# A change to a kernel

A Trainium2 kernel in raw Bass. Each change is traced through the code before it is run; then its result is given, and at the end why.

## The inputs

From the reference program:

~~~python
kernel_name = 'mk_vit_tower_cls_d1_tok_img1024_r4_d450f7'
~~~

The reference program's inputs, by name, type and shape:

~~~text
x: float32 [128, 3, 224, 224]
cls_tok: float32 [1, 1, 256]
L0_tok_W: float32 [256, 768]
L0_tok_b: float32 [256]
L0_attn_W_DQ: float32 [128, 16]
L0_attn_W_UQ: float32 [16, 128]
L0_attn_W_DKV: float32 [256, 16]
L0_attn_W_UKV: float32 [32, 256]
L0_attn_W_QR: float32 [64, 16]
L0_attn_W_KR: float32 [64, 16]
L0_attn_W_O: float32 [16, 16]
L0_attn_q_norm_w: float32 [16]
L0_attn_k_norm_w: float32 [16]
L0_ffn_cn_w1: float32 [256, 256]
L0_ffn_cn_b1: float32 [256]
L0_ffn_cn_w2: float32 [256, 128]
L0_ffn_cn_b2: float32 [128]
L0_ffn_cn_w3: float32 [128, 64]
L0_ffn_cn_b3: float32 [64]
L0_ffn_cn_w4: float32 [64, 1]
L0_ffn_cn_b4: float32 [1]
L0_ffn_gc_w1: float32 [256, 128]
L0_ffn_gc_b1: float32 [128]
L0_ffn_gc_w2: float32 [128, 64]
L0_ffn_gc_b2: float32 [64]
L0_ffn_gc_w3: float32 [64, 1]
L0_ffn_gc_b3: float32 [1]
L0_ffn_adaptive_range: float32 [1]
~~~

## The kernel

This version passes the check below. Parts that the changes do not touch are left out, as marked.

~~~python
from contextlib import ExitStack
import concourse.bass as bass
from concourse import mybir
F32 = mybir.dt.float32
BF16 = mybir.dt.bfloat16
F32R = mybir.dt.float32r
ALU = mybir.AluOpType
ACT = mybir.ActivationFunctionType
AX = mybir.AxisListType
P = 128
D = 256
FT = D // P
H = 16
HD = D // H
SLOT = 32
HG = H // 4
LN_EPS = 1e-5
RMS_EPS = 1.1920929e-07
NEG = -1e30
CYCLES = 3
LN_EXP_SET = 6
Q, K, V, R = range(4)
def build(nc, a, out):
    B, _, KT, NP = a["x"].shape
    T = NP + 1
    TS = [P, T - P]
    T1 = TS[1]
    TE = T + T % 2
    E1 = TE - P
    DL = a["wdq"].shape[0]
    NR = a["wqr"].shape[0]
# ... lines 32 to 34 left out
    h1_dram = nc.dram_tensor("h1_scratch", (B, T, D), F32, kind="Internal").ap()
    mx_dram = nc.dram_tensor("mx_scratch", (2, H, T), F32, kind="Internal").ap()
    ctx = ExitStack()
    with ctx:
        def sb(name, shape, dt=F32):
            return ctx.enter_context(nc.sbuf_tensor(name, shape, dt))
        def sem(name):
            return ctx.enter_context(nc.semaphore(name))
        ps = ctx.enter_context(nc.psum_tensor("ps", [P, 8, 512], F32))
        w_tok = sb("w_tok", [P, KT, D])
        tok_add = sb("tok_add", [P, 2, D])
        w_qkv = sb("w_qkv", [P, 4, 8, HD])
        wk_row = sb("wk_row", [P, HD])
        wq_row = sb("wq_row", [P, HD])
        ident = sb("ident", [P, P])
        ident_b = sb("ident_b", [P, P], BF16)
        ident_r = sb("ident_r", [P, P], F32R)
# ... lines 52 to 82 left out
        c_tf = sb("c_tf", [P, 1])
        c_gf = sb("c_gf", [P, 1])
        c_base = sb("c_base", [P, 1])
        xb = sb("xb", [P, 2, KT, T])
        h = sb("h", [P, 4, 2, D])
        h1 = sb("h1", [P, 2, 2, D])
        st = sb("st", [P, 2, 6])
# ... lines 90 to 109 left out
        with ExitStack() as first:
            def sb0(name, shape, dt=F32):
                return first.enter_context(nc.sbuf_tensor(name, shape, dt))
# ... lines 113 to 125 left out
        X = sb("X", [P, 2, 3, FT, N2])
# ... lines 127 to 138 left out
        SETS = ((0, 1, 2), (3, 4, 5))
        SBANK = (6, 7, 0, 1, 2, 3, 0, 1, 2, 3, 0, 1)
        W = (6, 7)
        KB, QB = (3, 4, 0, 5), (1, 2, 3, 4)
        HB = (4, 5)
        PB = ((4, 6), (7, 5))
        MB, CB = 0, (1, 2)
        s_w = sem("weights_loaded")
        s_blk = sem("qkv_blocks_loaded")
        s_cp = sem("pool_constants")
        s_cv = sem("dve_constants")
        s_k2 = sem("k2_spare_cleared")
        s_pw = sem("weight_products_ready")
        s_pwc = sem("weight_products_copied")
        x_loaded = [sem("x_loaded0"), sem("x_loaded1")]
        h1_stored = [sem("h1_stored0"), sem("h1_stored1")]
        tok_done = sem("tok_done")
        h_ready = sem("h_ready")
        bn_done = sem("bn_done")
        mv_ready = sem("mv_ready")
# ... lines 159 to 162 left out
        hnT_ready = sem("hnT_ready")
        qkv_done = sem("qkv_done")
        qkv_ready = sem("qkv_ready")
# ... lines 166 to 203 left out
        def two(name):
            return [sem(f"{name}_c{c}") for c in range(2)]
# ... lines 206 to 214 left out
        PAIRS = B // 4
        def pairs(eng, body):
            for i in range(PAIRS):
                body(i, i > 0, i < PAIRS - 1)
        def state(cyc):
            return 2 - cyc % 2 if cyc else 0
        block = ctx.enter_context(nc.Block())
        small_w = [
            (w_tok[:], a["w_tok"]),
            (tok_add[:, 0, :], a["tok_b"].partition_broadcast(P)),
            (tok_add[:, 1, :], a["tok_b"].partition_broadcast(P)),
            (wk_row[:], a["wk"].partition_broadcast(P)),
            (wq_row[:], a["wq"].partition_broadcast(P)),
            (wdq[:], a["wdq"]), (wuqT[:], a["wuqT"]), (wdkv[:], a["wdkv"]), (wukvT[:], a["wukvT"]),
            (wqr[:], a["wqr"]), (wkr[:], a["wkr"]), (woT[:], a["woT"]),
# ... lines 230 to 239 left out
            (gc_b2[:], a["gc_b2"].rearrange("(p o) -> p o", o=1)),
            (gc_b3[:, 0:1], a["gc_b3"].partition_broadcast(P)),
            (ar[:], a["ar"].partition_broadcast(P)),
        ]
        N_CV = 20
        N_W = 16 * (len(small_w) + 1)
        def images(eng, step):
            for n in range(-1, B + 3):
                step(n, n % 4)
        def there(m):
            return not isinstance(m, int) or 0 <= m < B
        def later(m, n):
            return not isinstance(m, int) or m >= n
        @block.sync
        def _(sp):
            for dst, src in small_w:
                sp.dma_start(dst, src).then_inc(s_w, 16)
            sp.wait_ge(s_w, N_W - 16)
            sp.dma_start(tok_add[0:1, 0, :], a["cls"]).then_inc(s_w, 16)
            def load_x(m, par):
                sp.dma_start(xb[:, par, :, 1:T], a["x"][m]).then_inc(x_loaded[par], 16)
            def store_h1(m, par):
                sp.wait_ge(h1_ready, m * 2 + 1)
                sp.dma_start(h1_dram[m, 0:P, :], h1[:, par, 0, :]).then_inc(h1_stored[par], 16)
                sp.wait_ge(h1_ready, m * 2 + 2)
                sp.dma_start(h1_dram[m, P:T, :], h1[0:T1, par, 1, :]).then_inc(h1_stored[par], 16)
            load_x(0, 0)
            load_x(1, 1)
            sp.wait_ge(s_cv, 1)
            sp.wait_ge(s_pwc, 5)
            for n in range(8):
                sp.dma_start(w_qkv[HD * n:HD * n + HD, :, n, :], small[:, :, :]).then_inc(s_blk, 16)
            sp.wait_ge(s_cv, N_CV)
            def pad(dst, src, pairs_, s):
                for c in range(2):
                    rows = slice(c * P // 2, c * P // 2 + P // 2)
                    sp.dma_start(dst[rows, c, pairs_, :].bitcast(F32), src[rows, pairs_, :].bitcast(F32)).then_inc(s, 16)
            def max_rows(m):
                sp.wait_ge(mxT_ready, m + 1)
                sp.dma_start(mx_dram[m % 2], mxT[:].bitcast(F32)).then_inc(mx_stored, 16)
                sp.wait_ge(mx_stored, m * 16 + 16)
                sp.wait_ge(qZ_loaded, m * 32 + 32)
                for c in range(2):
                    row = c * P // 2 + 3 * HD
                    sp.dma_start(qZ[row:row + 1, c, :, 0:T].bitcast(F32),
                                 mx_dram[m % 2:m % 2 + 1, c:H:2, :]).then_inc(mx_loaded, 16)
            def step(n, r):
                par = 1 - r % 2
                if there(n - 2):
                    max_rows(n - 2)
                if there(n - 3):
                    store_h1(n - 3, par)
                if there(n - 1):
                    for half in range(2):
                        sp.wait_ge(kT_ready, n * 4 + 2 * half - 2)
                        pad(kZ, kT[:, par], slice(4 * half, 4 * half + 4), kZ_loaded[half])
                    if there(n - 2):
                        sp.wait_ge(t_done, n * 12 - 12)
                    else:
                        sp.wait_ge(qT_ready, n * 4)
                    pad(qZ, qT, slice(0, H // 2), qZ_loaded)
                if there(n + 3):
                    sp.wait_ge(tok_done, n * 2 + 4)
                    load_x(n + 3, par)
            images(sp, step)
            for par in range(2):
                sp.wait_ge(h1_stored[par], 16 * B + 1)
            def load2(dst, i, c, s):
                for t in range(2):
                    src = h1_dram[:, t * P:t * P + TS[t], :].rearrange("(g n) p d -> g p n d", n=2)
                    sp.dma_start(dst[0:TS[t], c, t, :, :], src[i * 2 + c]).then_inc(s[c], 16)
# ... lines 311 to 313 left out
            def store_out(i, c):
                for t in range(2):
                    sp.wait_ge(y_ready[c], i * 2 + t + 1)
                    dst = out[:, t * P:t * P + TS[t], :].rearrange("(g n) p d -> g p n d", n=2)
                    sp.dma_start(dst[i * 2 + c], hk[0:TS[t], c, t, :, :]).then_inc(out_stored[c], 16)
            def next_hl(i):
                for c in range(2):
                    sp.wait_ge(hn2_ready[c], i * 4)
                    load2(hl, i, c, hl_loaded)
            def store_and_next_hk(i):
                for c in range(2):
                    store_out(i, c)
                    sp.wait_ge(out_stored[c], i * 32 + 32)
                    load2(hk, i + 1, c, hk_loaded)
# ... lines 328 to 338 left out
        def _(pool):
            g = nc.gpsimd
            g.memset(ident[:], 0.0).then_inc(s_cp, 1)
            g.memset(mask0[:], 0.0).then_inc(s_cp, 1)
            g.memset(mask1[:], 0.0).then_inc(s_cp, 1)
# ... lines 344 to 346 left out
            for par in range(2):
                g.memset(ve[:, par, :], 0.0).then_inc(h1_stored[par], 1)
            pool.wait_ge(s_cp, 6)
            g.affine_select(out=ident[:], in_=ident[:], compare_op=ALU.not_equal, fill=1.0, base=0,
# ... lines 351 to 357 left out
            def wait(semaphore, value):
                pool.wait_ge(semaphore, value).then_inc(pool_waits, 1)
            def norm(m, t):
                M = TS[t]
                n = m * 2 + t + 1
                wait(mv_ready, n)
                g.tensor_scalar(ve[:M, t, :], mv[:M, t, 1:2], LN_EPS, None, ALU.add).then_inc(ve_done, 1)
                pool.wait_ge(ve_done, n)
                g.tensor_tensor(rstd[:M, t, :], ve[:M, t, :], power[:M, 0:1], ALU.pow).then_inc(rstd_done, 1)
            def select(m, i):
                wait(e_done, m * 12 + 3 * i + 2)
                v = p0[:, i, :, 0:P]
                g.affine_select(out=v, in_=v, compare_op=ALU.is_ge, fill=0.0, base=0,
                                pattern=[[0, HG], [1, P]], channel_multiplier=-1).then_inc(m_done, 1)
                wait(e_done, m * 12 + 3 * i + 3)
                v = p1[:T1, i, :, :]
                g.affine_select(out=v, in_=v, compare_op=ALU.is_ge, fill=0.0, base=0,
                                pattern=[[0, HG], [1, T1]], channel_multiplier=-1).then_inc(m_done, 1)
            def k_weighted(m, r, t):
                M = TS[t]
                n = m * 2 + t + 1
                k = qkv[:M, r, t, K, :, 0:HD]
                wk = wk_row[:M, :].rearrange("p (o d) -> p o d", o=1).to_broadcast([M, H, HD])
                wait(qk_normed, n)
                g.tensor_tensor(k, k, wk, ALU.mult).then_inc(kw_done, 1)
                pool.wait_ge(kw_done, n)
                g.tensor_tensor(k, k, qkv[:M, r, t, R, :, 0:HD], ALU.add).then_inc(k_ready, 1)
            def k_low_part(m, r, t):
                M = TS[t]
                wait(k_high, m * 2 + t + 1)
                g.tensor_tensor(k2[:M, t, :, 2, :], qkv[:M, r, t, K, :, 0:HD], k2[:M, t, :, 0, :].bitcast(F32),
                                ALU.subtract).then_inc(k2_ready, 1)
            def q_low_part(m, r, t):
                M = TS[t]
                wait(q_high, m * 2 + t + 1)
                g.tensor_tensor(q2[:M, t, :, 1, :], qkv[:M, r, t, Q, :, 0:HD], q2[:M, t, :, 0, :].bitcast(F32),
                                ALU.subtract).then_inc(q2_ready, 1)
            def residual(m, r):
                for t in range(2):
                    M = TS[t]
                    pool.wait_ge(att_ready, m * 2 + t + 1)
                    if later(m, 2):
                        pool.wait_ge(h1_stored[r % 2], m * 16 - 16 * (r % 2) + 1)
                    g.tensor_tensor(h1[:M, r % 2, t, :], h[:M, r, t, :], att[:M, t, :], ALU.add)\
                     .then_inc(h1_ready, 1)
            def step(n, r):
                if there(n - 3):
                    residual(n - 3, (r + 1) % 4)
                if there(n):
                    k_weighted(n, r, 0)
                if there(n + 1):
                    norm(n + 1, 0)
                if there(n - 2):
                    select(n - 2, 0)
                    select(n - 2, 1)
                if there(n + 1):
                    norm(n + 1, 1)
                if there(n - 2):
                    select(n - 2, 2)
                    select(n - 2, 3)
                if there(n):
                    k_weighted(n, r, 1)
                    k_low_part(n, r, 0)
                    q_low_part(n, r, 0)
                    q_low_part(n, r, 1)
                    k_low_part(n, r, 1)
            pool.wait_ge(s_cv, N_CV)
            pool.wait_ge(s_w, N_W)
            images(pool, step)
            def norm2(i, c):
                wait(mv2_ready[c], i * 4 + 4)
                g.tensor_scalar(ve2[:, c, :], mv2[:, c, :, 1], LN_EPS, None, ALU.add).then_inc(ve2_done[c], 1)
                pool.wait_ge(ve2_done[c], i + 1)
                g.tensor_tensor(rstd2[:, c, :], ve2[:, c, :], power[:, 0:4], ALU.pow).then_inc(rstd2_done[c], 1)
# ... lines 432 to 435 left out
        def _(act):
            s = nc.scalar
            def copy(o, i_):
                return s.activation(o, i_, ACT.Copy)
            def exps(m, i):
                b0, b1, b2 = SETS[i % 2]
                for jj in range(2):
                    act.wait_ge(t_done, m * 12 + 3 * i + jj + 1)
                    s.activation(p0[:, i, 2 * jj:2 * jj + 2, :],
                                 ps[:, (b0, b1)[jj], 0:2 * TE].rearrange("p (a b) -> p a b", b=TE)[:, :, 0:T],
                                 ACT.Exp).then_inc(e_done, 1)
                act.wait_ge(t_done, m * 12 + 3 * i + 3)
                s.activation(p1[:T1, i, :, :], ps[:T1, b2, 0:4 * E1].rearrange("p (a b) -> p a b", b=E1)[:, :, 0:T1],
                             ACT.Exp).then_inc(e_done, 1)
            def hnT_copy(m, t):
                act.wait_ge(hnT_done, m * 2 + t + 1)
                a, b = t * P, t * P + TS[t]
                copy(hnT[:, :, a:b], ps[:, HB[t], 0:N2].rearrange("p (f n) -> p f n", f=FT)[:, :, a:b])\
                    .then_inc(hnT_ready, 1)
            def qkv_copy(m, r, t, g):
                M = TS[t]
                bank = ps[:M, PB[t][g], :]
                act.wait_ge(qkv_done, m * 4 + 2 * t + g + 1)
                s.activation(sq[:M, t].rearrange("p s (f g h) d -> p g (s f) (h d)", f=FT, g=2)[:, g],
                             bank[:, 0:D].rearrange("p (a e) -> p a e", a=4), ACT.Square).then_inc(sq_ready, 1)
                copy(qkv[:M, r, t, :, :, 0:HD].rearrange("p s (f g h) d -> p g (s f) h d", f=FT, g=2)[:, g],
                     bank.rearrange("p (a h d) -> p a h d", a=8, d=HD)).then_inc(qkv_ready, 1)
            def rms(m):
                act.wait_ge(ss_ready, m * 2 + 2)
                s.activation(ls[:], ss[:], ACT.Ln, bias=rms_eps[:, 0:1], scale=1.0 / HD).then_inc(ls_ready, 1)
                act.wait_ge(ls_ready, m + 1)
                s.activation(rs[:], ls[:], ACT.Exp, scale=-0.5).then_inc(rs_ready, 1)
            def q_high_part(m, r, t):
                M = TS[t]
                act.wait_ge(qk_normed, m * 2 + t + 1)
                x_ = qkv[:M, r, t, Q, :, 0:HD].rearrange("p h (o d) -> p h o d", o=1)
                copy(q2[:M, t, :, 0:3:2, :], x_.to_broadcast([M, H, 2, HD])).then_inc(q_high, 1)
            def ctx_copy(m, jj, done):
                act.wait_ge(pv_done, m * 2 + jj + 1)
                copy(ctxT[:, 2 * jj:2 * jj + 2, :], ps[:, W[jj], 0:N2].rearrange("p (a b) -> p a b", b=T))\
                    .then_inc(done, 1)
            def kT_copy(m, par, b):
                act.wait_ge(qk_transposed, m * 8 + b + 1)
                copy(kT[:, par, 2 * b:2 * b + 2, :], ps[:, KB[b], 0:2 * TE].rearrange("p (a b) -> p a b", b=TE))\
                    .then_inc(kT_ready, 1)
            def qT_copy(m, b):
                act.wait_ge(qk_transposed, m * 8 + 4 + b + 1)
                copy(qT[:, 2 * b:2 * b + 2, :], ps[:, QB[b], 0:2 * TE].rearrange("p (a b) -> p a b", b=TE))\
                    .then_inc(qT_ready, 1)
            def step(n, r):
                if there(n - 1):
                    kT_copy(n - 1, 1 - r % 2, 0)
                    kT_copy(n - 1, 1 - r % 2, 1)
                if there(n):
                    rms(n)
                if there(n - 1):
                    kT_copy(n - 1, 1 - r % 2, 2)
                    kT_copy(n - 1, 1 - r % 2, 3)
                if there(n - 1):
                    if there(n - 2):
                        act.wait_ge(qZ_loaded, n * 32 - 32)
                    qT_copy(n - 1, 0)
                    qT_copy(n - 1, 1)
                if there(n - 1):
                    qT_copy(n - 1, 2)
                    qT_copy(n - 1, 3)
                if there(n - 2):
                    for i in range(4):
                        exps(n - 2, i)
                if there(n + 1):
                    hnT_copy(n + 1, 0)
                if there(n):
                    q_high_part(n, r, 0)
                    q_high_part(n, r, 1)
                if there(n - 2):
                    ctx_copy(n - 2, 0, ctx0_ready)
                if there(n + 1):
                    hnT_copy(n + 1, 1)
                if there(n - 2):
                    ctx_copy(n - 2, 1, ctx1_ready)
                if there(n + 1):
                    for t in range(2):
                        for f in range(2):
                            qkv_copy(n + 1, (r + 1) % 4, t, f)
            s.add_instruction(mybir.InstLoadActFuncSet(name=nc.get_next_instruction_name(), ins=[], outs=[],
                                                       engine=s.engine, act_func_set_id=LN_EXP_SET))
            act.wait_ge(s_cv, N_CV)
            act.wait_ge(s_cp, 10)
            images(act, step)
            def x_copy(i, c):
                for f in range(FT):
                    act.wait_ge(x_done[c], i * 2 + f + 1)
                    copy(X[:, c, 0, f, :], ps[:, 4 * c + f, 0:N2]).then_inc(x_ready[c], 1)
            def gnet(i, c, l):
                act.wait_ge(g_done[c], i * 3 + l + 1)
                if l == 0:
                    s.activation(ga1[:, c, :], ps[:G1, 4 * c + 3, 0:2], ACT.Gelu, bias=gc_b1[:, 0:1],
                                 scale=1.0 / T).then_inc(g_ready[c], 1)
                elif l == 1:
                    s.activation(ga2[:, c, :], ps[:G2, 4 * c + 3, 0:2], ACT.Gelu, bias=gc_b2[:, 0:1])\
                     .then_inc(g_ready[c], 1)
                else:
                    s.activation(gth[:, c, :], ps[:, 4 * c + 3, 0:2], ACT.Tanh, bias=gc_b3[:, 1:2], scale=0.5)\
                     .then_inc(g_ready[c], 1)
# ... lines 540 to 595 left out
        def _(dve):
            v = nc.vector
            v.memset(w_qkv[:], 0.0).then_inc(s_cv, 1)
            v.memset(qkv[:], 0.0).then_inc(s_cv, 1)
            v.memset(xb[:, :, :, 0:1], 0.0).then_inc(s_cv, 1)
            v.memset(qZ[:].bitcast(F32), 0.0).then_inc(s_cv, 1)
            v.memset(kZ[:].bitcast(F32), 0.0).then_inc(s_cv, 1)
            v.memset(q2[:].bitcast(F32), 0.0).then_inc(s_cv, 1)
            v.memset(ss[:], 1.0).then_inc(s_cv, 1)
            v.memset(k2[:, :, :, 0:3, :].bitcast(F32), 0.0).then_inc(s_cv, 1)
            v.memset(k2[:, :, :, 3, :].bitcast(F32), 0.0).then_inc(s_k2, 1)
            dve.wait_ge(s_k2, 1)
            v.memset(k2[:, :, :, 3, 0:1].bitcast(F32), 1.0).then_inc(s_cv, 1)
            for b in W:
                v.memset(ps[:, b, :], 0.0).then_inc(s_cv, 1)
            dve.wait_ge(s_cv, 2)
            v.memset(qkv[:, :, :, V, :, HD:HD + 1].rearrange("p a t h o -> p (a t) h o"), 1.0).then_inc(s_cv, 1)
            dve.wait_ge(s_w, N_W)
            v.tensor_scalar(wq_row[:], wq_row[:], float(HD) ** -0.5, None, ALU.mult).then_inc(s_cv, 1)
            dve.wait_ge(s_cv, 13)
            v.tensor_tensor(wk_row[:], wk_row[:], wq_row[:], ALU.mult).then_inc(s_cv, 1)
            dve.wait_ge(s_cp, 10)
            v.memset(mv2[:], 1.0).then_inc(s_cv, 1)
            v.tensor_copy(ident_b[:], ident[:]).then_inc(s_cv, 1)
            v.tensor_copy(ident_r[:], ident[:]).then_inc(s_cv, 1)
            v.tensor_copy(cn_w4r[:], cn_w4[:, 0:1].to_broadcast([F3, P]))
            v.tensor_copy(gc_w3r[:], gc_w3[:, 0:1].to_broadcast([G2, P]))
            v.tensor_scalar(cn_b4[:, 1:2], cn_b4[:, 0:1], 0.5, None, ALU.mult)
            v.tensor_scalar(gc_b3[:, 1:2], gc_b3[:, 0:1], 0.5, None, ALU.mult)
            v.tensor_scalar(c_tf[:], sign[:], ar[:, 0:1], 0.3, ALU.mult, ALU.mult).then_inc(s_cv, 1)
            v.tensor_scalar(c_gf[:], sign[:], ar[:, 0:1], 0.7, ALU.mult, ALU.mult).then_inc(s_cv, 1)
            v.tensor_scalar(c_base[:], sign[:], 0.1, None, ALU.mult).then_inc(s_cv, 1)
            dve.wait_ge(s_pw, 4)
            v.tensor_copy(small[:, Q, :], ps[:HD, 0, 0:HD]).then_inc(s_pwc, 1)
# ... lines 630 to 633 left out
            v.tensor_copy(small[:, V, :], ps[:HD, 4, 0:HD]).then_inc(s_pwc, 1)
            def embed(m, par, t):
                M = TS[t]
                dve.wait_ge(tok_done, m * 2 + t + 1)
                if later(m, 4):
                    dve.wait_ge(h1_ready, m * 2 + t - 7)
                v.tensor_tensor(h[:M, par, t, :], ps[:M, W[t], 0:D], tok_add[:M, t, :], ALU.add)\
                 .then_inc(h_ready, 1)
            def stats(m, par, t):
                M = TS[t]
                n = m * 2 + t + 1
                dve.wait_ge(h_ready, n)
                v.bn_stats(st[:M, t, :], h[:M, par, t, :]).then_inc(bn_done, 1)
                dve.wait_ge(bn_done, n).then_inc(dve_waits, 1)
                v.bn_aggr(mv[:M, t, :], st[:M, t, :]).then_inc(mv_ready, 1)
            def hn_apply(m, par, t):
                M = TS[t]
                dve.wait_ge(rstd_done, m * 2 + t + 1)
                v.tensor_scalar(hn[:M, t, :], h[:M, par, t, :], mv[:M, t, 0:1], rstd[:M, t, :],
                                ALU.subtract, ALU.mult).then_inc(hn_ready, 1)
            def mxT_copy(m):
                dve.wait_ge(mx_transposed, m + 1)
                if m:
                    dve.wait_ge(mx_stored, m * 16)
                v.tensor_copy(mxT[:], ps[:H, MB, 0:T]).then_inc(mxT_ready, 1)
            def rms_sum(m, t):
                M = TS[t]
                dve.wait_ge(sq_ready, m * 4 + 2 * t + 2)
                v.tensor_reduce(ss[:M, t, :], sq[:M, t].rearrange("p s h d -> p (s h) d"), AX.X, ALU.add)\
                 .then_inc(ss_ready, 1)
            def rms_small(m):
                dve.wait_ge(ss_ready, m * 2 + 2)
                v.tensor_scalar(xh[:], ss[:], -0.5 / HD, -0.5 * RMS_EPS, ALU.mult, ALU.add).then_inc(xh_ready, 1)
                dve.wait_ge(rs_ready, m + 1)
                v.tensor_tensor(y2[:], rs[:], rs[:], ALU.mult).then_inc(y2_ready, 1)
                dve.wait_ge(xh_ready, m + 1)
                dve.wait_ge(y2_ready, m + 1)
                v.tensor_tensor(y2[:], y2[:], xh[:], ALU.mult).then_inc(y2x_ready, 1)
                dve.wait_ge(y2x_ready, m + 1)
                v.scalar_tensor_tensor(rms[:], y2[:], 1.5, rs[:], ALU.add, ALU.mult).then_inc(rms_ready, 1)
            def rms_mul(m, r_, t):
                M = TS[t]
                dve.wait_ge(rms_ready, m + 1)
                qk = qkv[:M, r_, t, Q:K + 1, :, 0:HD]
                r = rms[:M, t, :].rearrange("p (s h o) -> p s h o", s=2, o=1).to_broadcast([M, 2, H, HD])
                v.tensor_tensor(qk, qk, r, ALU.mult).then_inc(qk_normed, 1)
            def k_sum(m, r, t):
                M = TS[t]
                n = m * 2 + t + 1
                k = qkv[:M, r, t, K, :, 0:HD]
                dve.wait_ge(k_ready, n)
                if t == 0 and there(m - 1):
                    dve.wait_ge(qk_transposed, m * 8 - 4)
                k4 = k.rearrange("p h (o d) -> p h o d", o=1).to_broadcast([M, H, 2, HD])
                v.tensor_copy(k2[:M, t, :, 0:2, :], k4).then_inc(k_high, 1)
            def attend(m):
                for t in range(2):
                    M = TS[t]
                    c = ps[:M, CB[t], :].rearrange("p (h d) -> p h d", d=SLOT)
                    dve.wait_ge(ctx_transposed, m * 2 + t + 1)
                    v.reciprocal(rden[:M, t, :], c[:, :, HD]).then_inc(rden_done, 1)
                    dve.wait_ge(rden_done, m * 2 + t + 1)
                    if later(m, 1):
                        dve.wait_ge(h1_ready, m * 2 + t - 1)
                    r = rden[:M, t, :].rearrange("p (h o) -> p h o", o=1).to_broadcast([M, H, HD])
                    v.tensor_tensor(att[:M, t, :].rearrange("p (h d) -> p h d", d=HD), c[:, :, 0:HD], r,
                                    ALU.mult).then_inc(att_ready, 1)
            def maxima(m, i):
                n = m * 12 + 3 * i
                b0, b1, b2 = SBANK[3 * i:3 * i + 3]
                dve.wait_ge(s_done, n + 1)
                v.tensor_reduce(mx[:, 0, 4 * i:4 * i + 4], ps[:, b0, :].rearrange("p (a b) -> p a b", b=P),
                                AX.X, ALU.max, negate=True).then_inc(s_max, 1)
                for jj, b in enumerate((b1, b2)):
                    dve.wait_ge(s_done, n + 2 + jj)
                    v.tensor_reduce(mx[:T1, 1, 4 * i + 2 * jj:4 * i + 2 * jj + 2],
                                    ps[:T1, b, 0:2 * TE].rearrange("p (a b) -> p a b", b=TE),
                                    AX.X, ALU.max, negate=True).then_inc(s_max, 1)
            def step(n, r):
                xr = (r + 1) % 4
                if there(n):
                    rms_sum(n, 0)
                    rms_sum(n, 1)
                if there(n - 3):
                    attend(n - 3)
                if there(n):
                    rms_small(n)
                    rms_mul(n, r, 0)
                    rms_mul(n, r, 1)
                if there(n + 1):
                    embed(n + 1, xr, 0)
                    stats(n + 1, xr, 0)
                if there(n + 1):
                    hn_apply(n + 1, xr, 0)
                    embed(n + 1, xr, 1)
                    stats(n + 1, xr, 1)
                if there(n - 1):
                    maxima(n - 1, 0)
                if there(n + 1):
                    hn_apply(n + 1, xr, 1)
                if there(n - 1):
                    maxima(n - 1, 1)
                if there(n):
                    k_sum(n, r, 0)
                if there(n - 1):
                    maxima(n - 1, 2)
                if there(n):
                    k_sum(n, r, 1)
                if there(n - 1):
                    maxima(n - 1, 3)
                    mxT_copy(n - 1)
            images(dve, step)
            def stats2(i, c):
                dve.wait_ge(hl_loaded[c], i * 32 + 32)
                for k in range(4):
                    t, n = divmod(k, 2)
                    v.bn_stats(st2[:TS[t], c, k, :], hl[:TS[t], c, t, n, :]).then_inc(bn2_done[c], 1)
                dve.wait_ge(bn2_done[c], i * 4 + 4).then_inc(dve_waits, 1)
                for k in range(4):
                    M = TS[k // 2]
                    v.bn_aggr(mv2[:M, c, k, :], st2[:M, c, k, :]).then_inc(mv2_ready[c], 1)
            def apply2(i, c, first):
                dve.wait_ge(rstd2_done[c], i + 1)
                if not first:
                    dve.wait_ge(x_done[c], i * 2)
                for k in range(4):
                    t, n = divmod(k, 2)
                    M = TS[t]
                    v.tensor_scalar(hn2[:M, c, k, :], hl[:M, c, t, n, :], mv2[:M, c, k, 0:1],
                                    rstd2[:M, c, k:k + 1], ALU.subtract, ALU.mult).then_inc(hn2_ready[c], 1)
            def gsums(i, c):
                dve.wait_ge(x_ready[c], i * 2 + 2)
                v.tensor_reduce(gsum[:, c, :, :], X[:, c, 0, :, :].rearrange("p f (n t) -> p (f n) t", t=T), AX.X,
                                ALU.add).then_inc(gsum_ready[c], 1)
            def alphas(i, c):
                dve.wait_ge(g_ready[c], i * 3 + 3)
                v.tensor_scalar(alpha[:, c, :], gth[:, c, :], c_gf[:, 0:1], c_base[:, 0:1], ALU.mult, ALU.add)\
                 .then_inc(alpha_ready[c], 1)
            def update(i, c, cyc, first):
# ... lines 773 to 787 left out
                dve.wait_ge(u0_ready[c], n)
                v.tensor_tensor(new[:, 0, :], base[:, c, 0, :], u0[:, c, :], ALU.add).then_inc(x0_new[c], 1)
                v.scalar_tensor_tensor(u1[:, c, :], old[:, 0, :], c_tf[:, 0:1], th[:, c, :], ALU.mult, ALU.mult)\
                 .then_inc(u1_ready[c], 1)
# ... lines 792 to 794 left out
            def finish(i, c):
                dve.wait_ge(hk_loaded[c], i * 32 + 32)
                for t in range(2):
                    M = TS[t]
                    dve.wait_ge(y_done[c], i * 2 + t + 1)
                    y = hk[:M, c, t, :, :]
                    v.tensor_tensor(y, y, ps[:M, 4 * c + 2 + t, :].rearrange("p (n d) -> p n d", n=2), ALU.add)\
                     .then_inc(y_ready[c], 1)
# ... lines 803 to 838 left out
        def _(pe):
            t_ = nc.tensor
            pe.wait_ge(s_w, N_W)
            t_.matmul(ps[:HD, 0, 0:HD], wdq[:], wuqT[:], start=True, stop=True).then_inc(s_pw, 1)
            for c in range(2):
                mm = t_.matmul(ps[:HD, 1, 0:HD], wdkv[:, c, :], wukvT[:, c, 0:HD], start=c == 0, stop=c == 1)
# ... lines 845 to 847 left out
            mm.then_inc(s_pw, 1)
            t_.matmul(ps[:HD, 3, 0:HD], wkr[:], wqr[:], start=True, stop=True).then_inc(s_pw, 1)
            pe.wait_ge(s_pwc, 3)
            t_.matmul(ps[:HD, 4, 0:HD], a_v[:], woT[:], start=True, stop=True).then_inc(s_pw, 1)
            pe.wait_ge(s_cv, N_CV)
            pe.wait_ge(s_pwc, 5)
            pe.wait_ge(s_cp, 10)
            def tok(m, par, t, ks):
                M = TS[t]
                for k in ks:
                    mm = t_.matmul(ps[:M, W[t], 0:D], xb[:, par, k, t * P:t * P + M], w_tok[:, k, :],
                                   start=k == 0, stop=k == KT - 1)
                if KT - 1 in ks:
                    mm.then_inc(tok_done, 1)
            def mx_transpose(m):
                for t in range(2):
                    M = TS[t]
                    mm = t_.transpose(ps[:H, MB, t * P:t * P + M], mx[:M, t, :], ident[:M, :M])
                mm.then_inc(mx_transposed, 1)
            def hn_transpose(m, t):
                M = TS[t]
                pe.wait_ge(hn_ready, m * 2 + t + 1)
                for f in range(FT):
                    mm = t_.transpose(ps[:, HB[t], f * T + t * P:f * T + t * P + M],
                                      hn[:M, t, f * P:f * P + P], ident[:M, :M])
                mm.then_inc(hnT_done, 1)
            def project(m, t):
                M = TS[t]
                for f in range(FT):
                    for g in range(2):
                        rows = slice(g * P // 2, g * P // 2 + P // 2)
                        bank = ps[:M, PB[t][g], :].rearrange("p (s f e) -> p f s e", s=4, f=FT)
                        mm = t_.matmul(bank[:, f], hnT[rows, f, t * P:t * P + M],
                                       w_qkv[rows, :, 4 * g:4 * g + 4, :].rearrange("p s h d -> p s (h d)"),
                                       start=True, stop=True)
                        if f == FT - 1:
                            mm.then_inc(qkv_done, 1)
            def scoresT(m, par, i):
                n = m * 12 + 3 * i
                b0, b1, b2 = SETS[i % 2]
                def products(b, x_, j, keys, queries, last):
                    M, N = keys.stop - keys.start, queries.stop - queries.start
                    mm = t_.matmul(ps[:M, b, x_ * 2 * N:x_ * 2 * N + 2 * N].rearrange("p (a b) -> p a b", b=N),
                                   kT[:, par, j, keys], qZ[:, :, j, queries], start=x_ == 0, stop=last)
                    if last:
                        mm.then_inc(t_done, 1)
# ... lines 894 to 905 left out
            def pv(m, r, jj):
                pe.wait_ge(m_done, m * 8 + 4 * jj + 4)
                for j2 in range(2):
                    j = 2 * jj + j2
                    for i in range(4):
                        t_.matmul(ps[SLOT * i:SLOT * i + HD + 1, W[jj], j2 * T:j2 * T + T],
                                  qkv[:, r, 0, V, 4 * j + i, :], p0[:, j, i, :], start=True, stop=False,
                                  tile_position=(0, SLOT * i))
                    for i in range(4):
                        mm = t_.matmul(ps[SLOT * i:SLOT * i + HD + 1, W[jj], j2 * T + P:j2 * T + T],
                                       qkv[:T1, r, 1, V, 4 * j + i, :], p1[:T1, j, i, :], start=False, stop=True,
                                       tile_position=(0, SLOT * i))
                mm.then_inc(pv_done, 1)
            def qk_transpose(x2, banks, b):
                for j2 in range(2):
                    h = 2 * (2 * b + j2)
                    for t in range(2):
                        M = (P, E1)[t]
                        mm = t_.transpose(ps[:, banks[b], j2 * TE + t * P:j2 * TE + t * P + M].bitcast(F32R),
                                          x2[:M, t, h:h + 2, :, :].rearrange("p h s d -> p (h s d)"),
                                          ident_r[:M, :M])
                mm.then_inc(qk_transposed, 1)
            def ctx_transpose(m, t):
                M = TS[t]
                for j in range(4):
                    mm = t_.transpose(ps[:M, CB[t], j * P:j * P + P], ctxT[:, j, t * P:t * P + M], ident[:, :])
                mm.then_inc(ctx_transposed, 1)
            def scores(m, i):
                for u in range(3):
                    use = 3 * i + u
                    b = SBANK[use]
                    if use < 2 and there(m + 2):
                        pe.wait_ge(h_ready, m * 2 + 5 + use)
                    elif 2 <= use < 6 and there(m - 1):
                        pe.wait_ge(e_done, m * 12 + use - 7)
                    elif use >= 6:
                        pe.wait_ge(s_max, m * 12 + use - 3)
                    if u == 0:
                        for x_ in range(2):
# ... lines 945 to 949 left out
                    else:
                        j = 2 * i + u - 1
                        bank = ps[:T1, b, 0:2 * TE].rearrange("p (a b) -> p a b", b=TE)
                        t_.matmul(bank, qT[:, j, P:T], kZ[:, :, j, :], start=True, stop=False)
                        t_.matmul(bank[:, :, P:TE], ident_b[:T1, :T1], mask1[:T1], start=False, stop=True)\
                          .then_inc(s_done, 1)
            def step(n, r):
                m, o, x = n - 1, n - 2, n + 1
                xpar = 1 - r % 2
                def embed_part(t, part):
                    if there(x):
                        if part == 0:
                            if t == 0:
                                pe.wait_ge(x_loaded[xpar], x * 8 + 16 - 8 * xpar)
                            if there(n):
                                pe.wait_ge(qkv_ready, n * 4 + 2 + t)
                        tok(x, xpar, t, (2 * part, 2 * part + 1))
                if there(m):
                    pe.wait_ge(k2_ready, n * 2)
                    qk_transpose(k2, KB, 0)
                    if there(n):
                        pe.wait_ge(qkv_ready, n * 4 + 1)
                    qk_transpose(k2, KB, 1)
                embed_part(0, 0)
                if there(m):
# ... lines 975 to 977 left out
                    if there(n):
                        pe.wait_ge(qkv_ready, n * 4 + 4)
                    qk_transpose(k2, KB, 3)
                elif there(n):
                    pe.wait_ge(qkv_ready, n * 4 + 4)
                embed_part(0, 1)
                if there(n - 3):
# ... lines 985 to 1020 left out
                if there(o):
                    if there(m):
                        pe.wait_ge(s_max, n * 12 - 11)
                    elif there(x):
                        pe.wait_ge(h_ready, x * 2 + 1)
                    pv(o, (r + 2) % 4, 0)
                if there(x):
                    hn_transpose(x, 1)
                if there(o):
                    if there(m):
                        pe.wait_ge(s_max, n * 12 - 10)
                    elif there(x):
                        pe.wait_ge(h_ready, x * 2 + 2)
                    pv(o, (r + 2) % 4, 1)
                if there(m):
                    pe.wait_ge(kZ_loaded[1], n * 32)
                    scores(m, 2)
                if there(x):
                    if isinstance(n, int) and n == -1:
                        pe.wait_ge(s_blk, 128)
                    pe.wait_ge(hnT_ready, x * 2 + 1)
                    if there(o):
                        pe.wait_ge(ctx0_ready, n - 1)
                    project(x, 0)
# ... lines 1045 to 1060 left out
            def x_transpose(i, c):
                pe.wait_ge(hn2_ready[c], i * 4 + 4)
                for f in range(FT):
                    for k in range(4):
                        t, n = divmod(k, 2)
                        M = TS[t]
                        mm = t_.transpose(ps[:, 4 * c + f, n * T + t * P:n * T + t * P + M],
                                          hn2[:M, c, k, f * P:f * P + P], ident[:M, :M])
                    mm.then_inc(x_done[c], 1)
# ... lines 1070 to 1081 left out
            def layer(i, c, cyc, l, prev=True, nxt=True):
# ... lines 1083 to 1104 left out
                elif l == 2:
                    pe.wait_ge(l_ready[c], n + 3)
                    pe.wait_ge(g_ready[c], i * 3 + 6 if last and nxt and c else i * 3 + 4 if last and nxt else i * 3 + 3)
                    t_.matmul(ps[:F3, 4 * c + 3, 0:N2], cn_w3[:], a2[:, c, :], start=True, stop=True)\
                      .then_inc(l_done[c], 1)
# ... lines 1110 to 1113 left out
            def y_transpose(i, c, nxt):
# ... lines 1115 to 1118 left out
                for t in range(2):
                    M = TS[t]
# ... lines 1121 to 1166 left out
def kernel(**inputs):
    import numpy as np
    import concourse.bacc as bacc
    from concourse.bass_utils import run_bass_kernel_spmd
    def lay(name, prefix="L0_"):
        return np.asarray(inputs[prefix + name])
    x = np.asarray(inputs["x"])
    B, C, Hh, Ww = x.shape
    S = 16
    gh, gw = Hh // S, Ww // S
    KT = C * S * S // P
    patches = x.reshape(B, C, gh, S, gw, S).transpose(0, 1, 3, 5, 2, 4).reshape(B, KT, P, gh * gw)
    w = lay("tok_W")
    arrays = {
        "x": patches.transpose(0, 2, 1, 3),
        "cls": np.asarray(inputs["cls_tok"]).reshape(1, D),
        "w_tok": w.T.reshape(KT, P, D).transpose(1, 0, 2),
        "tok_b": lay("tok_b"),
        "wdq": lay("attn_W_DQ"), "wuqT": lay("attn_W_UQ").T,
        "wdkv": lay("attn_W_DKV").reshape(2, P, HD).transpose(1, 0, 2),
        "wukvT": lay("attn_W_UKV").T.reshape(2, P, 2 * HD).transpose(1, 0, 2),
        "wqr": lay("attn_W_QR"), "wkr": lay("attn_W_KR"), "woT": lay("attn_W_O").T,
        "wq": lay("attn_q_norm_w"), "wk": lay("attn_k_norm_w"), "ar": lay("ffn_adaptive_range"),
    }
    for n in ("cn_w1", "cn_b1", "cn_w2", "cn_b2", "cn_w3", "cn_b3", "cn_w4", "cn_b4",
# ... lines 1192 to 1196 left out
    for n, arr in arrays.items():
        arr = np.ascontiguousarray(arr)
        feeds[f"in_{n}"] = arr
        aps[n] = nc.dram_tensor(f"in_{n}", arr.shape, mybir.dt.from_np(arr.dtype), kind="ExternalInput").ap()
    shape = (B, gh * gw + 1, D)
    out = nc.dram_tensor("out", shape, F32, kind="ExternalOutput").ap()
# ... lines 1203 to 1206 left out
~~~

## The check

Each version is built for the chip and then run in the instruction-level simulator with its race detector on. The run must end, and the outputs must be finite and agree with the reference within bounds. A version can fail by a data race, a semaphore race, a deadlock, NaN or inf, wrong values, a read of memory that it has not written, or a refusal by the build. The simulator fills memory that was never written with NaN and refuses most reads of bytes that still belong to an earlier tile.

## Change 1, to the kernel above

~~~diff
--- before.py
+++ after.py
@@ -42,7 +42,8 @@
             return ctx.enter_context(nc.semaphore(name))
         ps = ctx.enter_context(nc.psum_tensor("ps", [P, 8, 512], F32))
         w_tok = sb("w_tok", [P, KT, D])
-        tok_add = sb("tok_add", [P, 2, D])
+        tok_bT = sb("tok_bT", [P, FT])
+        clsT = sb("clsT", [P, FT])
         w_qkv = sb("w_qkv", [P, 4, 8, HD])
         wk_row = sb("wk_row", [P, HD])
         wq_row = sb("wq_row", [P, HD])
@@ -83,7 +84,8 @@
         c_tf = sb("c_tf", [P, 1])
         c_gf = sb("c_gf", [P, 1])
         c_base = sb("c_base", [P, 1])
-        xb = sb("xb", [P, 2, KT, T])
+        xb = sb("xb", [P, 2, KT, NP])
+        hT = sb("hT", [P, 2, FT, T])
         h = sb("h", [P, 4, 2, D])
         h1 = sb("h1", [P, 2, 2, D])
         st = sb("st", [P, 2, 6])
@@ -152,7 +154,9 @@
         s_pwc = sem("weight_products_copied")
         x_loaded = [sem("x_loaded0"), sem("x_loaded1")]
         h1_stored = [sem("h1_stored0"), sem("h1_stored1")]
-        tok_done = sem("tok_done")
+        tok_done = sem("tokT_done")
+        hT_ready = sem("hT_ready")
+        h_transposed = sem("h_transposed")
         h_ready = sem("h_ready")
         bn_done = sem("bn_done")
         mv_ready = sem("mv_ready")
@@ -221,8 +225,8 @@
         block = ctx.enter_context(nc.Block())
         small_w = [
             (w_tok[:], a["w_tok"]),
-            (tok_add[:, 0, :], a["tok_b"].partition_broadcast(P)),
-            (tok_add[:, 1, :], a["tok_b"].partition_broadcast(P)),
+            (tok_bT[:], a["tok_bT"]),
+            (clsT[:], a["clsT"]),
             (wk_row[:], a["wk"].partition_broadcast(P)),
             (wq_row[:], a["wq"].partition_broadcast(P)),
             (wdq[:], a["wdq"]), (wuqT[:], a["wuqT"]), (wdkv[:], a["wdkv"]), (wukvT[:], a["wukvT"]),
@@ -241,10 +245,10 @@
             (gc_b3[:, 0:1], a["gc_b3"].partition_broadcast(P)),
             (ar[:], a["ar"].partition_broadcast(P)),
         ]
-        N_CV = 20
-        N_W = 16 * (len(small_w) + 1)
+        N_CV = 21
+        N_W = 16 * len(small_w)
         def images(eng, step):
-            for n in range(-1, B + 3):
+            for n in range(-2, B + 3):
                 step(n, n % 4)
         def there(m):
             return not isinstance(m, int) or 0 <= m < B
@@ -254,10 +258,8 @@
         def _(sp):
             for dst, src in small_w:
                 sp.dma_start(dst, src).then_inc(s_w, 16)
-            sp.wait_ge(s_w, N_W - 16)
-            sp.dma_start(tok_add[0:1, 0, :], a["cls"]).then_inc(s_w, 16)
             def load_x(m, par):
-                sp.dma_start(xb[:, par, :, 1:T], a["x"][m]).then_inc(x_loaded[par], 16)
+                sp.dma_start(xb[:, par, :, :], a["x"][m]).then_inc(x_loaded[par], 16)
             def store_h1(m, par):
                 sp.wait_ge(h1_ready, m * 2 + 1)
                 sp.dma_start(h1_dram[m, 0:P, :], h1[:, par, 0, :]).then_inc(h1_stored[par], 16)
@@ -298,9 +300,9 @@
                     else:
                         sp.wait_ge(qT_ready, n * 4)
                     pad(qZ, qT, slice(0, H // 2), qZ_loaded)
-                if there(n + 3):
-                    sp.wait_ge(tok_done, n * 2 + 4)
-                    load_x(n + 3, par)
+                if there(n + 4) and n >= -2:
+                    sp.wait_ge(tok_done, n * 2 + 6)
+                    load_x(n + 4, r % 2)
             images(sp, step)
             for par in range(2):
                 sp.wait_ge(h1_stored[par], 16 * B + 1)
@@ -403,18 +405,14 @@
             def step(n, r):
                 if there(n - 3):
                     residual(n - 3, (r + 1) % 4)
+                if there(n + 1):
+                    norm(n + 1, 0)
+                    norm(n + 1, 1)
                 if there(n):
                     k_weighted(n, r, 0)
-                if there(n + 1):
-                    norm(n + 1, 0)
                 if there(n - 2):
-                    select(n - 2, 0)
-                    select(n - 2, 1)
-                if there(n + 1):
-                    norm(n + 1, 1)
-                if there(n - 2):
-                    select(n - 2, 2)
-                    select(n - 2, 3)
+                    for i in range(4):
+                        select(n - 2, i)
                 if there(n):
                     k_weighted(n, r, 1)
                     k_low_part(n, r, 0)
@@ -597,7 +595,6 @@
             v = nc.vector
             v.memset(w_qkv[:], 0.0).then_inc(s_cv, 1)
             v.memset(qkv[:], 0.0).then_inc(s_cv, 1)
-            v.memset(xb[:, :, :, 0:1], 0.0).then_inc(s_cv, 1)
             v.memset(qZ[:].bitcast(F32), 0.0).then_inc(s_cv, 1)
             v.memset(kZ[:].bitcast(F32), 0.0).then_inc(s_cv, 1)
             v.memset(q2[:].bitcast(F32), 0.0).then_inc(s_cv, 1)
@@ -611,8 +608,10 @@
             dve.wait_ge(s_cv, 2)
             v.memset(qkv[:, :, :, V, :, HD:HD + 1].rearrange("p a t h o -> p (a t) h o"), 1.0).then_inc(s_cv, 1)
             dve.wait_ge(s_w, N_W)
+            for b in range(2):
+                v.tensor_copy(hT[:, b, :, 0], clsT[:]).then_inc(s_cv, 1)
             v.tensor_scalar(wq_row[:], wq_row[:], float(HD) ** -0.5, None, ALU.mult).then_inc(s_cv, 1)
-            dve.wait_ge(s_cv, 13)
+            dve.wait_ge(s_cv, 14)
             v.tensor_tensor(wk_row[:], wk_row[:], wq_row[:], ALU.mult).then_inc(s_cv, 1)
             dve.wait_ge(s_cp, 10)
             v.memset(mv2[:], 1.0).then_inc(s_cv, 1)
@@ -634,11 +633,16 @@
             v.tensor_copy(small[:, V, :], ps[:HD, 4, 0:HD]).then_inc(s_pwc, 1)
             def embed(m, par, t):
                 M = TS[t]
-                dve.wait_ge(tok_done, m * 2 + t + 1)
+                dve.wait_ge(h_transposed, m * 2 + 2)
                 if later(m, 4):
                     dve.wait_ge(h1_ready, m * 2 + t - 7)
-                v.tensor_tensor(h[:M, par, t, :], ps[:M, W[t], 0:D], tok_add[:M, t, :], ALU.add)\
-                 .then_inc(h_ready, 1)
+                v.tensor_copy(h[:M, par, t, :], ps[:M, W[1], t * D:t * D + D]).then_inc(h_ready, 1)
+            def embed_copy(m, buf, ft):
+                dve.wait_ge(tok_done, m * 2 + ft + 1)
+                if m >= 2:
+                    dve.wait_ge(h_transposed, m * 2 - 2)
+                v.tensor_scalar(hT[:, buf, ft, 1:T], ps[:, W[ft], 0:NP], tok_bT[:, ft:ft + 1], None,
+                                ALU.add).then_inc(hT_ready, 1)
             def stats(m, par, t):
                 M = TS[t]
                 n = m * 2 + t + 1
@@ -716,21 +720,27 @@
                     rms_sum(n, 1)
                 if there(n - 3):
                     attend(n - 3)
+                if there(n + 1):
+                    embed(n + 1, xr, 0)
+                    embed(n + 1, xr, 1)
                 if there(n):
                     rms_small(n)
+                if there(n + 1):
+                    stats(n + 1, xr, 0)
+                    stats(n + 1, xr, 1)
+                if there(n):
                     rms_mul(n, r, 0)
                     rms_mul(n, r, 1)
                 if there(n + 1):
-                    embed(n + 1, xr, 0)
-                    stats(n + 1, xr, 0)
+                    hn_apply(n + 1, xr, 0)
+                if there(n + 2):
+                    embed_copy(n + 2, r % 2, 0)
                 if there(n + 1):
-                    hn_apply(n + 1, xr, 0)
-                    embed(n + 1, xr, 1)
-                    stats(n + 1, xr, 1)
+                    hn_apply(n + 1, xr, 1)
+                if there(n + 2):
+                    embed_copy(n + 2, r % 2, 1)
                 if there(n - 1):
                     maxima(n - 1, 0)
-                if there(n + 1):
-                    hn_apply(n + 1, xr, 1)
                 if there(n - 1):
                     maxima(n - 1, 1)
                 if there(n):
@@ -852,13 +862,20 @@
             pe.wait_ge(s_cv, N_CV)
             pe.wait_ge(s_pwc, 5)
             pe.wait_ge(s_cp, 10)
-            def tok(m, par, t, ks):
-                M = TS[t]
+            def tok(m, par, ft, ks):
                 for k in ks:
-                    mm = t_.matmul(ps[:M, W[t], 0:D], xb[:, par, k, t * P:t * P + M], w_tok[:, k, :],
+                    mm = t_.matmul(ps[:, W[ft], 0:NP], w_tok[:, k, ft * P:ft * P + P], xb[:, par, k, :],
                                    start=k == 0, stop=k == KT - 1)
                 if KT - 1 in ks:
                     mm.then_inc(tok_done, 1)
+            def h_transpose(m, buf):
+                pe.wait_ge(hT_ready, m * 2 + 2)
+                for t in range(2):
+                    M = TS[t]
+                    for ft in range(FT):
+                        mm = t_.transpose(ps[:M, W[1], t * D + ft * P:t * D + ft * P + P],
+                                          hT[:, buf, ft, t * P:t * P + M], ident[:, :])
+                    mm.then_inc(h_transposed, 1)
             def mx_transpose(m):
                 for t in range(2):
                     M = TS[t]
@@ -934,8 +951,10 @@
                 for u in range(3):
                     use = 3 * i + u
                     b = SBANK[use]
-                    if use < 2 and there(m + 2):
-                        pe.wait_ge(h_ready, m * 2 + 5 + use)
+                    if use < 2 and there(m + 3):
+                        pe.wait_ge(hT_ready, m * 2 + 7 + use)
+                    elif use == 1 and there(m + 2):
+                        pe.wait_ge(h_ready, m * 2 + 6)
                     elif 2 <= use < 6 and there(m - 1):
                         pe.wait_ge(e_done, m * 12 + use - 7)
                     elif use >= 6:
@@ -954,16 +973,21 @@
                         t_.matmul(bank[:, :, P:TE], ident_b[:T1, :T1], mask1[:T1], start=False, stop=True)\
                           .then_inc(s_done, 1)
             def step(n, r):
-                m, o, x = n - 1, n - 2, n + 1
-                xpar = 1 - r % 2
-                def embed_part(t, part):
-                    if there(x):
-                        if part == 0:
-                            if t == 0:
-                                pe.wait_ge(x_loaded[xpar], x * 8 + 16 - 8 * xpar)
+                m, o, x, y = n - 1, n - 2, n + 1, n + 2
+                ypar = r % 2
+                def embed_part(ft, part):
+                    if there(y):
+                        if part == 0 and ft == 0:
+                            pe.wait_ge(x_loaded[ypar], y * 8 + 16 - 8 * ypar)
                             if there(n):
-                                pe.wait_ge(qkv_ready, n * 4 + 2 + t)
-                        tok(x, xpar, t, (2 * part, 2 * part + 1))
+                                pe.wait_ge(qkv_ready, n * 4 + 2)
+                        elif part == 0 and there(x):
+                            pe.wait_ge(h_ready, x * 2 + 2)
+                        tok(y, ypar, ft, (2 * part, 2 * part + 1))
+                if there(x):
+                    if there(n):
+                        pe.wait_ge(qkv_ready, n * 4 + 3)
+                    h_transpose(x, 1 - r % 2)
                 if there(m):
                     pe.wait_ge(k2_ready, n * 2)
                     qk_transpose(k2, KB, 0)
@@ -1021,16 +1045,12 @@
                 if there(o):
                     if there(m):
                         pe.wait_ge(s_max, n * 12 - 11)
-                    elif there(x):
-                        pe.wait_ge(h_ready, x * 2 + 1)
                     pv(o, (r + 2) % 4, 0)
                 if there(x):
                     hn_transpose(x, 1)
                 if there(o):
                     if there(m):
                         pe.wait_ge(s_max, n * 12 - 10)
-                    elif there(x):
-                        pe.wait_ge(h_ready, x * 2 + 2)
                     pv(o, (r + 2) % 4, 1)
                 if there(m):
                     pe.wait_ge(kZ_loaded[1], n * 32)
@@ -1038,6 +1058,8 @@
                 if there(x):
                     if isinstance(n, int) and n == -1:
                         pe.wait_ge(s_blk, 128)
+                    if there(y) and not there(m):
+                        pe.wait_ge(hT_ready, y * 2 + 2)
                     pe.wait_ge(hnT_ready, x * 2 + 1)
                     if there(o):
                         pe.wait_ge(ctx0_ready, n - 1)
@@ -1179,9 +1201,9 @@
     w = lay("tok_W")
     arrays = {
         "x": patches.transpose(0, 2, 1, 3),
-        "cls": np.asarray(inputs["cls_tok"]).reshape(1, D),
+        "clsT": np.asarray(inputs["cls_tok"]).reshape(-1, P).T,
         "w_tok": w.T.reshape(KT, P, D).transpose(1, 0, 2),
-        "tok_b": lay("tok_b"),
+        "tok_bT": lay("tok_b").reshape(-1, P).T,
         "wdq": lay("attn_W_DQ"), "wuqT": lay("attn_W_UQ").T,
         "wdkv": lay("attn_W_DKV").reshape(2, P, HD).transpose(1, 0, 2),
         "wukvT": lay("attn_W_UKV").T.reshape(2, P, 2 * HD).transpose(1, 0, 2),
~~~

### Trace

1. Hunks in order.
- SBUF: `tok_add` becomes `tok_bT`, `clsT` [P, FT]. `xb` narrows to NP. `hT` [P, 2, FT, T] is new.
- Semaphores: `hT_ready` and `h_transposed` are new. `tok_done` keeps its variable name; only the name passed to `sem` changes.
- `small_w`: two entries swapped. `N_CV` becomes 21, and `N_W` loses the extra 16. The cls DMA and its wait are gone.
- `images` starts at -2. `load_x` fills all of `xb`, and the prefetch is n+4.
- Pool: both `norm` calls come ahead of `k_weighted`, and the selects are contiguous.
- DVE: the `xb` memset is removed and two `hT` column copies are added. `embed` reads bank 7. `embed_copy` reads banks 6 and 7. The step is reordered.
- PE: `tok` is transposed into banks 6/7. `h_transpose` writes bank 7. Waits change in `scores`, `embed_part`, `pv` and `project`.
- Host: `clsT`, `tok_bT`.

2. Do the start constants agree? The s_cv order is now w_qkv 1, qkv 2, qZ 3, kZ 4, q2 5, ss 6, k2 7, k2 ones 8, two `ps` memsets 10, V ones 11, `hT` 13, wq_row 14, wk_row 15, mv2 16, ident_b 17, ident_r 18, c_tf, c_gf, c_base 21. `dve.wait_ge(s_cv, 14)` covers wq_row, and `N_CV = 21` is exact. `small_w` keeps its length, and the one later DMA is gone, so `N_W = 16 * len(small_w)` matches. `clsT` and `tok_bT` are read after `dve.wait_ge(s_w, N_W)`.

3. Is the arithmetic the same? `tok` gives out[d, token] = w_tok[:, k, ft block].T @ xb: M = 128, N = NP, one bank. `embed_copy` adds the per-partition bias `tok_bT[:, ft:ft + 1]` to columns 1..T-1, and column 0 holds cls without bias, as before. Host `reshape(-1, P).T` puts element ft*P+p at [p, ft], which fits. `h_transpose` puts token block t at columns t*D + ft*P, 512 fp32 in all. That is one full bank, the limit the Trainium skill gives. `embed` takes `t * D:t * D + D`. The values agree.

4. Operands: DVE `tensor_scalar` has one PSUM tensor and an fp32 [P,1] scalar. PE reads `hT` from SBUF with fp32 `ident[:, :]` as K = 128. The transposes overwrite disjoint columns, so has_written bits cause no lost sum. All legal.

5. `xb` ring. Image y uses parity y%2 = `r % 2`. `y * 8 + 16 - 8 * ypar` gives 16, 16, 32, 32 for y = 0..3. SP at n = -2 waits `tok_done` 2 (image 0 done), then loads image 2 into parity 0; at n = -1 it waits 4 and loads 3. Each wait covers image n+2, the last reader of that buffer. At the end `there(n + 4)` stops it at image B-1. Every column of `xb` is now loaded, so the dropped memset leaves nothing unwritten.

6. `hT` ring. `embed_copy(n + 2, r % 2, ...)` uses buffer m%2; `h_transpose(x, 1 - r % 2)` uses the same parity. Could image 2 overwrite image 0 too soon? It waits `h_transposed` 2, which is both t of image 0. `h_transpose(m)` waits `hT_ready` 2m+2. Column 0 comes before `s_cv` 21, which PE awaited. Closed.

7. Bank 7, middle step n. Its last use in step n-1 is `project`, t=1, g=0 (`PB[1][0]` = 7), third in the qkv count. `pe.wait_ge(qkv_ready, n * 4 + 3)` covers its reader. For n = -1 the last use is `tok(0)`, and `hT_ready` 2 covers that. DVE `embed` waits `h_transposed` 2m+2, so it reads after all four transposes. Then `tok(y)`, ft=1, starts after `h_ready, x * 2 + 2`. At n = -2 no x exists and the bank is only memset. Ordered.

8. Bank 6. `tok(y)`, ft=0, follows `qkv_ready` n*4+2, the reader of `PB[0][1]` = 6. At n = -1 the earlier `hT_ready` 2 covers `embed_copy(0, 0, 0)`. `scores` use 0 waits `hT_ready` 2m+7 = 2y+1, and use 1 waits 2y+2. At n = B-2 there is no y: use 0 needs only the qkv read already awaited by `h_transpose`, and use 1 waits `h_ready` m*2+6 for `embed(x)`. At n = B-1, `qkv_ready` n*4+4 stands before the last k2 transpose.

9. Removed waits in `pv`: the elif needed o and x present with m absent. Since m lies between them, that branch never runs. `project` at n = -1 and n = 0 has no scores before it; the added `hT_ready, y * 2 + 2` orders both banks after `embed_copy`. From n = 1, `scores(m, 2)` first waits `s_max` m*12+3, past the maxima of banks 6 and 7.

10. Deadlock, step n. PE's `h_transpose` needs only step n-1 results. DVE runs `attend(n-3)` before `embed`, and `attend` awaits `ctx_transposed`. Where y exists, PE waits for `h_ready` only at the first ft=1 part. The printed PE code issues the first two ft=0 parts and reaches `if there(n - 3):` before any printed ft=1 call. The ft=1 call sites fall in omitted lines, so their exact place is not seen.

11. Onward. `rms_small` needs ACT `rms`, which follows two kT copies fed by PE transposes placed before that point. `stats` then feeds both Pool norms, which now wait on other engines for nothing but `mv_ready`, after a residual that needs only `attend` and older stores. `hn_apply` therefore advances, and `embed_copy` ft=0 and ft=1 need `tok`, which PE issues ahead of `scores`: the old use 1 wait already required t=1 to be issued there. `maxima` follow. `k_weighted(n, 0)` awaits `qk_normed`, produced before `hn_apply`. No cycle in printed lines. At n = -2 only `tok(0)`, `embed_copy(0)` and one load act.

12. Does earlier `hn_ready` expose a WAR? `hn_apply(n+1)` overwrites `hn` read by `hn_transpose(n)` in PE step n-1. `embed` awaited transposes issued in PE step n, and matmuls complete in program order by the Trainium skill, so the read is over. For PSUM bank 5, the old order implied only the exps through i=1 and `e_done` 7, short of the i=3 read; guarding it cannot have rested on the moved lines. `mv` is reread only after `hn_apply` of the prior image; `rstd` is rewritten after the new `mv_ready`, later than that read.

13. Space: +16T + 16 against -2048 - 8KT bytes per partition. T is at most 256, so growth is under about 2 KiB. The total cannot be formed.

14. Weighing: every new buffer and bank handover found its wait. The riskiest access is PE's reuse of bank 7 for transposed tokens and then the next `tok`, closed by `qkv_ready` n*4+3 and `h_ready` x*2+2. The remaining doubt is the omitted placement of the ft=1 parts. The forecast is a pass.

Verdict before the run: it passes the check (chance of passing: 81 in 100).

### Result

The version passed the check. It also gave the right result on a Trainium2 chip.

## Why change 1 passed

A near version failed with a data race:

~~~text
PsumBankConflict: PSUM bank conflict (core 0): PE WRITE(ps) and the earlier DVE READ(ps) both use PSUM bank 7, partitions 0-31, and nothing orders them: the earlier instruction is DVE instruction #43 and engine PE is only synchronized with DVE instructions through #42.
[cut]
~~~

From that version to this one:

~~~diff
--- before.py
+++ after.py
@@ -1059,4 +1059,6 @@
                     if isinstance(n, int) and n == -1:
                         pe.wait_ge(s_blk, 128)
+                    if there(y) and not there(m):
+                        pe.wait_ge(hT_ready, y * 2 + 2)
                     pe.wait_ge(hnT_ready, x * 2 + 1)
                     if there(o):
~~~

The easiest place to break is bank 7 at the start of the pipeline. `embed_copy(n + 2, r % 2, 1)` is now DVE's read of `ps[:, W[1], 0:NP]`, and it stands after `hn_apply(n + 1, xr, 1)`. In the same step `project` writes that bank, since `PB[1][0]` is 7.

Through the hn path PE waits only as far as `hn_ready` for t=1. That covers the ft=0 copy from bank 6, which DVE issues earlier, but not the ft=1 copy.

From n = 1 the `scores` waits fill the gap: `pe.wait_ge(hT_ready, m * 2 + 7 + use)` gives 2y+1 and 2y+2. At n = -1 and n = 0 there is no m, so no scores run. There `if there(y) and not there(m):` with `pe.wait_ge(hT_ready, y * 2 + 2)` supplies the order: 4 at n = -1 and 6 at n = 0.

The near version lacks exactly these two lines. Its message has PE writing bank 7 against DVE read #43, with PE synchronized only through #42. Likely #42 is `hn_apply` for t=1 and #43 the ft=1 `embed_copy` at n = -1.

The rule that two engines must be ordered on one PSUM bank and quadrant comes from the message and from the Trainium skill's PSUM page.

The trace in hindsight. Step 9 decided it: it names the added `hT_ready, y * 2 + 2` as the order for both banks before `project` at n = -1 and n = 0. It did not separate the banks: bank 6 is already covered by the `hn_ready` wait for t=1, so bank 7 is the one that needs the line.



Step 10 rested on left-out lines for the place of the ft=1 parts, and step 12 left the guard of bank 5 unseen. The simulator pass settles both for the simulated run: no cycle and no reported conflict. The right result on the chip is a separate observation.

To carry over. When a PSUM read moves behind another instruction on its engine, check the first pipeline trips, where the waits that order the next write to that bank may sit inside a block that does not run yet.
